# A change to a kernel

A Trainium2 kernel in raw Bass. Each change is traced through the code before it is run; then its result is given, and at the end why.

## The inputs

From the reference program:

~~~python
kernel_name = 'mk_flamingo_gated_d4_seqx_r4_9e7516'
~~~

The reference program's inputs, by name, type and shape:

~~~text
x: float32 [8, 112, 1024]
ctx_4096: float32 [8, 375, 1024]
g_xattn: float32 [4]
g_ffn: float32 [4]
L0_xattn_Wq: float32 [1536, 1024]
L0_xattn_Wk: float32 [384, 1024]
L0_xattn_Wv: float32 [384, 1024]
L0_xattn_Wo: float32 [1024, 1536]
L0_ffn_qweight: int8 [1024, 1024]
L0_ffn_wparams: float32 [1024]
L0_ffn_bias: float32 [1024]
L1_xattn_Wq: float32 [1024, 1024]
L1_xattn_bq: float32 [1024]
L1_xattn_Wk: float32 [1024, 1024]
L1_xattn_bk: float32 [1024]
L1_ffn_Wq: float32 [64, 1024]
L1_ffn_Wr: float32 [48, 64]
L1_ffn_aux_keys: float32 [256, 64]
L1_ffn_aux_values: float32 [256, 1024]
L1_ffn_Wvd: float32 [64, 1024]
L1_ffn_Wvu: float32 [1024, 64]
L1_ffn_Wu1: float32 [256, 1024]
L1_ffn_bu1: float32 [256]
L1_ffn_Wu2: float32 [1, 256]
L1_ffn_bu2: float32 [1]
L1_ffn_gate_w1: float32 []
L1_ffn_gate_bias: float32 []
L1_ffn_log_rel: float32 [256]
L2_xattn_Wq: float32 [1024, 1024]
L2_xattn_Wk: float32 [1024, 256]
L2_xattn_Wv: float32 [1024, 256]
L2_xattn_Wo: float32 [1024, 1024]
L2_ffn_w_gate_up: float32 [8192, 1024]
L2_ffn_w_down: float32 [1024, 4096]
L3_xattn_affine_w: float32 [16]
L3_xattn_affine_b: float32 [1]
L3_ffn_gate_w: float32 [8, 1024]
L3_ffn_lora_A: float32 [8, 64, 1024]
L3_ffn_lora_B: float32 [8, 1024, 64]
~~~

## The kernel

This version passes the check below. Parts that the changes do not touch are left out, as marked.

~~~python
from contextlib import ExitStack
import concourse.bass as bass
from concourse import mybir
F32 = mybir.dt.float32
BF16 = mybir.dt.bfloat16
FP8 = mybir.dt.float8e4
I8 = mybir.dt.int8
U32 = mybir.dt.uint32
ALU = mybir.AluOpType
ACT = mybir.ActivationFunctionType
AX = mybir.AxisListType.X
B, Q, D = 8, 112, 1024
CTX = 375
P = 128
KC = D // P
# ... lines 16 to 21 left out
class Banks:
    def __init__(self, nc, ctx):
        self.tile = [ctx.enter_context(nc.psum_tensor(f"bank{k}", [P, 512], F32)) for k in range(8)]
        self.full = [ctx.enter_context(nc.semaphore(f"bank_full{k}")) for k in range(8)]
        self.free = [ctx.enter_context(nc.semaphore(f"bank_free{k}")) for k in range(8)]
        self.used = [0] * 8
class Turns:
    def __init__(self, banks, order, rounds):
        self.banks, self.at, self.per = banks, {}, [0] * 8
        for name, k in order:
            self.at[name] = (k, self.per[k])
            self.per[k] += 1
        self.start = list(banks.used)
        for k in range(8):
            banks.used[k] += rounds * self.per[k]
    def tile(self, name):
        return self.banks.tile[self.at[name][0]]
    def full(self, name):
        return self.banks.full[self.at[name][0]]
    def free(self, name):
        return self.banks.free[self.at[name][0]]
    def count(self, name, turn):
        k, n = self.at[name]
        return turn * self.per[k] + (self.start[k] + n + 1)
class Scope:
    def __init__(self, nc, ctx, stage):
        self.nc, self.ctx, self.stage = nc, ctx, stage
        self.sems = []
        ctx.callback(self.clear)
    def sb(self, name, shape, dt=F32):
        return self.ctx.enter_context(self.nc.sbuf_tensor(f"{self.stage}_{name}", shape, dt))
    def sem(self, name):
        self.sems.append(self.nc.alloc_semaphore(f"{self.stage}_{name}"))
        return self.sems[-1]
    def clear(self):
        if self.sems:
            self.nc.clear_and_free_semaphores(self.sems)
            self.nc.all_engine_barrier()
class Early:
    def __init__(self, nc, ctx, stage, weights):
        self.weights = weights
        self.sb = {n: ctx.enter_context(nc.sbuf_tensor(f"{stage}_{n}", shape, F32)) for n, (shape, _) in weights.items()}
        self.loaded = {n: nc.alloc_semaphore(f"{stage}_{n}_loaded") for n in weights}
# ... lines 65 to 70 stand in the diff
        self.ident = s.sb("ident", [P, P])
        self.identb = s.sb("identb", [P, P], BF16)
        self.gates = s.sb("gates", [P, 8])
def rows(v, n):
    return v.rearrange("(a d) -> a d", a=1).broadcast_to([n, v.shape[0]])
def fold(w):
    return w.rearrange("(k p) n -> p k n", p=P)
def setup(nc, C, banks, g_xattn, g_ffn, masks):
    with ExitStack() as ctx:
        s = Scope(nc, ctx, "setup")
        loaded = s.sem("loaded")
        block = ctx.enter_context(nc.Block())
        @block.sync
        def _(sp):
            sp.dma_start(C.ident[:], masks["ident"]).then_inc(loaded, 16)
            sp.dma_start(C.gates[:, 0:4], rows(g_xattn, P)).then_inc(loaded, 16)
            sp.dma_start(C.gates[:, 4:8], rows(g_ffn, P)).then_inc(loaded, 16)
        @block.scalar
        def _(act):
            act.wait_ge(loaded, 48)
            act.activation(C.gates[:], C.gates[:], ACT.Tanh)
        @block.vector
        def _(dve):
            dve.wait_ge(loaded, 48)
            dve.tensor_copy(C.identb[:], C.ident[:])
        @block.tensor
        def _(pe):
            for k in range(8):
                pe.sem_inc(banks.free[k], 1)
def stream_x(sp, x, x_in, x_out, x_loaded, x_done, x_stored):
    for s in range(2):
        sp.dma_start(x[:, s, :], x_in[s]).then_inc(x_loaded[s], 16)
    def store(b, p, s):
        sp.wait_ge(x_done, b + 1)
        sp.dma_start(x_out[b], x[:, s, :]).then_inc(x_stored[s], 16)
        sp.wait_ge(x_stored[s], p * 16 + 16)
    with sp.Fori(0, PAIRS - 1) as p:
        for s in range(2):
            store(p * 2 + s, p, s)
            sp.dma_start(x[:, s, :], x_in[p * 2 + (s + 2)]).then_inc(x_loaded[s], 16)
# ... lines 111 to 116 left out
def stream_ahead(sp, x, z, x_in, x_out, x_loaded, z_loaded, x_done, x_stored, z_used):
    for s in range(2):
        sp.dma_start(x[:, s, :], x_in[s]).then_inc(x_loaded[s], 16)
    def pair(p, last):
        if not last:
            for s in range(2):
                sp.wait_ge(*z_used(s, p))
                sp.dma_start(z[:, s, :], x_in[p * 2 + (s + 2)]).then_inc(z_loaded[s], 16)
        for s in range(2):
            sp.wait_ge(x_done, p * 2 + (s + 1))
            sp.dma_start(x_out[p * 2 + s], x[:, s, :]).then_inc(x_stored[s], 16)
            sp.wait_ge(x_stored[s], p * 16 + 16)
            if not last:
                sp.dma_start(x[:, s, :], x_in[p * 2 + (s + 2)]).then_inc(x_loaded[s], 16)
    every_pair(sp, pair)
class Norm:
    def __init__(self, s, n):
        self.stats = s.sb("ln_stats", [Q, n, 2, 6])
        self.mv = s.sb("ln_mv", [Q, n, 2])
        self.std = s.sb("ln_std", [Q, n, 1])
        self.rstd = s.sb("ln_rstd", [Q, n, 1])
        self.var_ready = s.sem("var_ready")
        self.std_ready = s.sem("std_ready")
    def statistics(self, dve, x, i):
        for h in range(2):
            dve.bn_stats(self.stats[:, i, h, :], x[:, h * 512:(h + 1) * 512])
        dve.drain()
        dve.bn_aggr(self.mv[:, i, :], self.stats[:, i, :, :])
        dve.drain()
        dve.tensor_scalar(self.std[:, i, :], self.mv[:, i, 1:2], EPS, None, ALU.add).then_inc(self.var_ready, 1)
# ... lines 147 to 149 left out
    def in_place(self, dve, z, z_loaded, p, z_ready):
# ... lines 151 to 153 left out
        for s in range(2):
            self.scale(dve, z[:, s, :], z[:, s, :], s, p * 2 + s).then_inc(z_ready, 1)
# ... lines 156 to 160 left out
class Nearest:
    def __init__(self, s, tiles, slots, ranks, A, spare=None):
        self.tiles, self.slots, self.ranks, self.A = tiles, slots, ranks, A
        n = len(tiles)
        self.xy, self.here = s.sb("xy", [P, slots, 2, D]), s.sb("here", [P, slots, 2, KC])
        own = [s.sb(f"near_far{i}", [P, 2, D]) for i in range(2 if spare is None else 1)]
        self.work = [t[:] for t in own] + ([] if spare is None else [spare])
        self.top, self.rank = s.sb("top", [P, 2, 8]), s.sb("rank", [P, n, 2, 8], U32)
        self.xy_loaded = [s.sem(f"xy_loaded{i}") for i in range(slots)]
        self.xy_free, self.here_ready, self.sq_ready, self.sq_free, self.rank_ready, self.rank_stored = (
            s.sem(n) for n in ("xy_free", "here_ready", "sq_ready", "sq_free", "rank_ready", "rank_stored"))
# ... lines 172 to 175 left out
    def load(self, sp, b, slot):
        sp.wait_ge(self.xy_free, b + 1)
        sp.dma_start(self.xy[:, slot], self.A["planes"][b].rearrange("(a n) -> a n", a=1).broadcast_to([P, 2 * D])
                     .rearrange("p (c n) -> p c n", c=2)).then_inc(self.xy_loaded[slot], 16)
        sp.dma_start(self.here[:, slot], self.A["points"][b]).then_inc(self.xy_loaded[slot], 16)
# ... lines 181 to 211 left out
    def store(self, eng, b):
        t0, n = self.tiles[0], len(self.tiles)
        eng.wait_ge(self.rank_ready, b + 1)
        eng.dma_start(self.ranks[b][:, t0:t0 + n, :].rearrange("p t k -> p (t k)"), self.rank[:].rearrange("p t a k -> p (t a k)"))\
           .then_inc(self.rank_stored, 16)
    def stored(self, eng):
        eng.wait_ge(self.rank_stored, 16 * B + 16)
# ... lines 219 to 227 left out
def quantised_ffn(nc, C, banks, gate, x_in, x_out, qweightT, wparams, bias, early):
# ... lines 229 to 231 left out
    with ExitStack() as ctx:
        s_ = Scope(nc, ctx, "qffn")
# ... lines 234 to 236 left out
        bi = s_.sb("bias", [Q, D])
# ... lines 238 to 244 left out
        x_loaded = [s_.sem(f"x_loaded{b}") for b in range(B)]
        w_loaded, rows_loaded, w_cast, rows_scaled = (s_.sem(n) for n in ("w_loaded", "rows_loaded", "w_cast", "rows_scaled"))
        var_ready, std_ready, shift_ready, z_ready = (s_.sem(n) for n in ("var_ready", "std_ready", "shift_ready", "z_ready"))
        q_ready, qT_ready, bias_added, x_done, x_stored = (
            s_.sem(n) for n in ("q_ready", "qT_ready", "bias_added", "x_done", "x_stored"))
        turns = Turns(banks, [(("T", b), b % 2) for b in range(B)]
                      + [(("y", b, n), 2 + 2 * (b % 2) + n) for b in range(B) for n in range(2)], 1)
        block = ctx.enter_context(nc.Block())
        @block.sync
        def _(sp):
            sp.dma_start(x[:, 0, :], x_in[0]).then_inc(x_loaded[0], 16)
            sp.dma_start(w8[:].bitcast(U32), fold(qweightT)).then_inc(w_loaded, 16)
            for b in range(1, 3):
                sp.dma_start(x[:, b, :], x_in[b]).then_inc(x_loaded[b], 16)
            sp.dma_start(wp[:], rows(wparams, Q)).then_inc(rows_loaded, 16)
            sp.dma_start(bi[:], rows(bias, Q)).then_inc(rows_loaded, 16)
            for b in range(3, B):
                sp.dma_start(x[:, b, :], x_in[b]).then_inc(x_loaded[b], 16)
            sp.wait_ge(x_loaded[B - 1], 16)
            early.load(sp)
            for b in range(B):
                sp.wait_ge(x_done, b + 1)
                sp.dma_start(x_out[b], x[:, b, :]).then_inc(x_stored, 16)
            sp.wait_ge(x_stored, 16 * B)
        @block.vector
        def _(dve):
            def statistics(b):
                dve.wait_ge(x_loaded[b], 16)
                for h in range(2):
                    dve.bn_stats(stats[:, b, h, :], x[:, b, h * 512:(h + 1) * 512])
                dve.drain()
                dve.bn_aggr(mv[:, b, :], stats[:, b, :, :])
                dve.drain()
                dve.tensor_scalar(std[:, b, :], mv[:, b, 1:2], EPS, None, ALU.add).then_inc(var_ready, 1)
# ... lines 279 to 284 left out
            def quantised(b):
                s = b % 2
                dve.wait_ge(z_ready, b + 1)
# ... lines 288 to 298 left out
            def finished(b):
# ... lines 300 to 307 left out
                dve.tensor_tensor(x[:, b, :], x[:, b, :], y[:], ALU.add).then_inc(x_done, 1)
# ... lines 309 to 384 left out
def turn_rows(pe, C, turns, src, name, s, p, n=2):
# ... lines 386 to 392 left out
def copy_turned(act, turns, dst, name, s, p, ready, n=2):
# ... lines 394 to 399 left out
def project(pe, turns, lhsT, w, name, s, p, n=2):
# ... lines 401 to 407 left out
def plain_attention(nc, C, banks, gate, x_in, x_out, A, nearest, early):
    SCALE = float(D) ** -0.5
    with ExitStack() as ctx:
        s_ = Scope(nc, ctx, "plain")
# ... lines 412 to 420 left out
        points = Nearest(s_, [5, 6, 7], 2, nearest, A)
        norm = Norm(s_, 2)
        wq_loaded, wk_loaded, b_loaded = early.loaded["wq"], early.loaded["wk"], s_.sem("b_loaded")
        x_loaded = [s_.sem(f"x_loaded{i}") for i in range(2)]
        x_stored = [s_.sem(f"x_stored{i}") for i in range(2)]
# ... lines 426 to 428 left out
        z_ready, zT_ready, qT_ready, tT_ready = (s_.sem(n) for n in ("z_ready", "zT_ready", "qT_ready", "tT_ready"))
# ... lines 430 to 435 left out
        turns = Turns(banks, order, PAIRS)
# ... lines 437 to 591 left out
def memory_ffn(nc, C, banks, gate, x_in, x_out, A, early):
    BOT, RDIM, NSLOT, HU = 64, 48, 256, 256
    TAU_LOW, TAU_HIGH, EARLY_EXIT = 0.5, 2.0, 0.05
    with ExitStack() as ctx:
        s_ = Scope(nc, ctx, "mem")
# ... lines 597 to 615 left out
        x_loaded = [s_.sem(f"x_loaded{b}") for b in range(B)]
# ... lines 617 to 620 left out
        z_ready, zT_ready, query_ready, hid_ready, rq_ready, learned_ready, un_ready, gate_ready = (
            s_.sem(n) for n in ("z_ready", "zT_ready", "query_ready", "hid_ready", "rq_ready", "learned_ready", "un_ready", "gate_ready"))
        max_ready, w_ready, wT_ready, v_ready, x_done, x_stored = (
# ... lines 624 to 638 left out
        turns = Turns(banks, order, 1)
# ... lines 640 to 646 left out
        def _(sp):
            def load(b):
                sp.dma_start(x[:, b, :], x_in[b]).then_inc(x_loaded[b], 16)
# ... lines 650 to 668 left out
        def _(pe):
# ... lines 670 to 742 left out
            def values(p):
                t = ("v", p)
                pe.wait_ge(wT_ready, p * 2 + 2)
                pe.wait_ge(turns.free(t), turns.count(t, 0))
                for c in range(2):
                    mm = pe.matmul(turns.tile(t)[0:BOT, 0:2 * Q], av[:, c, :], wT[:, c, :, :], start=(c == 0), stop=(c == 1))
                mm.then_inc(turns.full(t), 1)
# ... lines 750 to 776 left out
        def _(act):
# ... lines 778 to 792 left out
            def hidden(p):
                t = ("hid", p)
                act.wait_ge(turns.full(t), turns.count(t, 0))
                for c in range(2):
                    op = act.activation(hidT[:, p % 2, c, :], turns.tile(t)[:, c * 2 * Q:(c + 1) * 2 * Q], ACT.Gelu_apprx_tanh,
                                        bias=bu1[:, c:c + 1])
# ... lines 799 to 846 left out
        def _(dve):
            gc = C.gates[0:Q, gate:gate + 1]
            def statistics(b):
                dve.wait_ge(x_loaded[b], 16)
                for h in range(2):
                    dve.bn_stats(stats[:, b, h, :], x[:, b, h * 512:(h + 1) * 512])
                dve.drain()
                dve.bn_aggr(mv[:, b, :], stats[:, b, :, :])
# ... lines 855 to 971 left out
def latent_attention(nc, C, banks, gate, x_in, x_out, A, nearest):
# ... lines 973 to 979 left out
    with ExitStack() as ctx:
        s_ = Scope(nc, ctx, "latent")
# ... lines 982 to 992 left out
        points = Nearest(s_, [0, 1, 2, 3, 4], 1, nearest, A, wide[:].rearrange("p (c n) -> p c n", c=2))
        norm = Norm(s_, 1)
        wk_loaded, wv_loaded, wq_loaded, wo_loaded = (s_.sem(n) for n in ("wk_loaded", "wv_loaded", "wq_loaded", "wo_loaded"))
        x_loaded = [s_.sem(f"x_loaded{i}") for i in range(2)]
        x_stored = [s_.sem(f"x_stored{i}") for i in range(2)]
        hT_free, ctx_loaded, passed, y_free = (s_.sem(n) for n in ("hT_free", "ctx_loaded", "passed", "y_free"))
        z_ready, zT_ready, v_ready, kT_ready, qT_ready = (
            s_.sem(n) for n in ("z_ready", "zT_ready", "v_ready", "kT_ready", "qT_ready"))
# ... lines 1001 to 1007 left out
        turns = Turns(banks, order, B)
# ... lines 1009 to 1253 left out
def grouped_attention(nc, C, banks, gate, x_in, x_out, A, wall, scales, codes, early, nearest, numbers):
    HD, QUADS = 32, 8
# ... lines 1256 to 1259 left out
    PLAN = [([("k0", 0, 4)], ["w0"], [("k0", 4, 6)], [("k0", 6, 8), "w1", "o"]),
# ... lines 1261 to 1267 left out
    with ExitStack() as ctx:
        s_ = Scope(nc, ctx, "grouped")
# ... lines 1270 to 1279 left out
        scale, rscale, part = s_.sb("scale", [P, 2, 4]), s_.sb("rscale", [P, 2, 4]), s_.sb("part", [P, 4])
        CH = 114
# ... lines 1282 to 1288 left out
        norm = Norm(s_, 1)
        x_loaded = [s_.sem(f"x_loaded{i}") for i in range(2)]
        x_stored = [s_.sem(f"x_stored{i}") for i in range(2)]
        ctx_loaded = [s_.sem(f"ctx_loaded{i}") for i in range(2)]
        z_loaded = s_.sem("z_loaded")
        z_ready, zT_ready, k_ready, v_ready, q_ready, qT_ready = (
            s_.sem(n) for n in ("z_ready", "zT_ready", "k_ready", "v_ready", "q_ready", "qT_ready"))
        max_ready, exp_ready, sum_ready, probs_ready, pT_ready, last_ready, oT_ready, x_done = (
            s_.sem(n) for n in ("max_ready", "exp_ready", "sum_ready", "probs_ready", "pT_ready", "last_ready", "oT_ready", "x_done"))
        def at(item, g):
# ... lines 1299 to 1320 left out
        for g in range(BEGIN, END):
            first, middle, ahead, last = PLAN[g % QUADS]
# ... lines 1323 to 1345 left out
        turns = Turns(banks, order, 1)
# ... lines 1347 to 1408 left out
        def _(pe):
            for n in ("wk", "wv", "wq", "wo"):
                pe.wait_ge(early.loaded[n], 16)
# ... lines 1412 to 1418 left out
            def do(items, g):
                for item in items:
# ... lines 1421 to 1433 left out
                    elif kind == "k":
                        if n == 0:
                            pe.wait_ge(early.loaded["ctx0"], 16)
# ... lines 1437 to 1441 left out
                    elif kind == "zT":
                        pe.wait_ge(z_ready, n + 1)
# ... lines 1444 to 1486 left out
            for g in range(BEGIN, END):
                first, middle, ahead, last = PLAN[g % QUADS]
# ... lines 1489 to 1500 left out
        def _(act):
# ... lines 1502 to 1557 left out
            for g in range(BEGIN, END):
                first, middle, ahead, last = PLAN[g % QUADS]
# ... lines 1560 to 1578 left out
        def _(dve):
# ... lines 1580 to 1588 left out
            def scaled(u):
                slot, m = u % 2, 4 if u % 3 < 2 else 1
                sc, rs = scale[:, slot, 0:m], rscale[:, slot, 0:m]
                if m == 1:
                    dve.tensor_reduce(sc, part[:], AX, ALU.max)
                    dve.drain()
                divide(dve, sc, rs, 7.0)
                dve.tensor_scalar(sc, sc, 1e-8, None, ALU.max)
                dve.drain()
                dve.reciprocal(rs, sc)
                dve.drain()
                for i in range(4):
                    w = raw[:, slot, i * D:(i + 1) * D]
                    dve.tensor_scalar(w, w, rscale[:, slot, i % m:i % m + 1], MAGIC, ALU.mult, ALU.add)
                dve.drain()
# ... lines 1604 to 1632 left out
            def result(n, i):
                t = ("y", n, i)
                c = slice(i * 512, (i + 1) * 512)
                if i == 0:
                    dve.wait_ge(x_loaded[n % 2], n // 2 * 16 + 16)
                dve.wait_ge(turns.full(t), turns.count(t, 0))
                dve.scalar_tensor_tensor(out=x[:, n % 2, c], in0=turns.tile(t)[0:Q, :], scalar=C.gates[0:Q, gate:gate + 1],
                                         in1=x[:, n % 2, c], op0=ALU.mult, op1=ALU.add).then_inc(turns.free(t), 1)
                if i == 1:
                    dve.drain().then_inc(x_done, 1)
            def numbered():
# ... lines 1644 to 1660 left out
            for g in range(BEGIN, END):
                first, middle, ahead, last = PLAN[g % QUADS]
# ... lines 1663 to 1672 left out
                if r == 0 and b + 1 < B:
                    dve.wait_ge(z_loaded, 16 * (b + 2))
                    norm.statistics(dve, z[:], 0)
                if r == 1 and b + 1 < B:
                    norm.scale(dve, z[:], z[:], 0, b + 1).then_inc(z_ready, 1)
                if r == 0 and b == B:
                    numbered()
                rounded_for(ahead, g)
                rounded_for(last, g)
                if r in (1, 2, 4, 5, 6, 7):
                    u = 3 * b + {1: 3, 2: 3, 4: 4, 5: 4, 6: 5, 7: 5}[r]
                    if 0 <= u < UNITS:
                        if r in (1, 4, 6):
# ... lines 1686 to 1697 stand in the diff
        x, z = s_.sb("x", [Q, 2, D]), s_.sb("z", [Q, D])
        ha, hb = s_.sb("ha", [Q, F]), s_.sb("hb", [Q, F])
        y = s_.sb("y", [Q, 512])
        q, hq = s_.sb("q", [Q, D], BF16), s_.sb("hq", [Q, F], BF16)
# ... lines 1702 to 1706 left out
        norm = Norm(s_, 1)
# ... lines 1708 to 1710 left out
        x_loaded = [s_.sem(f"x_loaded{i}") for i in range(2)]
        x_stored = [s_.sem(f"x_stored{i}") for i in range(2)]
# ... lines 1713 to 1720 left out
        ahead = Turns(banks, order, B)
        turns = Turns(banks, [(("h", i), 4 + i % 2) for i in range(8)], B)
# ... lines 1723 to 1732 left out
        def _(sp):
            sp.dma_start(z[:], x_in[0]).then_inc(z_loaded, 16)
            sp.dma_start(sgu[:], scales[0:16].rearrange("u p r -> p u r")).then_inc(sgu_loaded, 16)
            for i in range(4):
                for u in (2 * i, 8 + 2 * i):
                    sp.dma_start(wgu[:, u:u + 2, :].bitcast(U32), codes[u:u + 2].rearrange("u p w -> p u w"))\
                      .then_inc(gu_loaded[i], 16)
            sp.dma_start(had[:], A["hadamard"]).then_inc(wd_loaded, 16)
            sp.dma_start(sd[:], scales[16:24].rearrange("u p r -> p u r")).then_inc(wd_loaded, 16)
            sp.dma_start(wd[:].bitcast(U32), codes[16:24].rearrange("u p w -> p u w")).then_inc(wd_loaded, 16)
            for s in range(2):
                sp.dma_start(x[:, s, :], x_in[s]).then_inc(x_loaded[s], 16)
            sp.wait_ge(q_ready, 1)
            sp.dma_start(z[:], x_in[1]).then_inc(z_loaded, 16)
            def store(b, slot, turn):
                sp.wait_ge(x_done, b + 1)
                sp.dma_start(x_out[b], x[:, slot, :]).then_inc(x_stored[slot], 16)
                sp.wait_ge(x_stored[slot], turn * 16 + 16)
            def sequence(b, slot, turn, first, gate_up, quantise):
                if quantise:
                    sp.wait_ge(q_ready, b + 2)
                    sp.dma_start(z[:], x_in[b + 2]).then_inc(z_loaded, 16)
                if not first:
# ... lines 1756 to 1761 stand in the diff
        def _(pe):
            def entered(b, slot):
                t = "xT"
                pe.wait_ge(q_ready, b + 1)
                pe.wait_ge(ahead.free(t), ahead.count(t, b))
                o = ahead.tile(t)[:].bitcast(BF16)
                for k in range(KC):
                    mm = pe.transpose(o[:, k * Q:(k + 1) * Q], q[:, k * P:(k + 1) * P], C.identb[0:Q, 0:Q])
                mm.then_inc(ahead.full(t), 1)
                t = "sx"
                pe.wait_ge(ahead.free(t), ahead.count(t, b))
                pe.matmul(ahead.tile(t)[:, 0:Q], sx[:, slot:slot + 1].broadcast_to([Q, P]), C.ident[0:Q, 0:Q], start=True, stop=True)\
                  .then_inc(ahead.full(t), 1)
            def gate_and_up(b, between=lambda j: None):
                pe.wait_ge(qT_ready, b + 1)
                for j in range(STEPS):
                    between(j)
                    for name, u0 in (("g", 0), ("u", 8)):
                        t = (name, j)
                        pe.wait_ge(ahead.free(t), ahead.count(t, b))
# ... lines 1782 to 1788 left out
                        mm.then_inc(ahead.full(t), 1)
# ... lines 1790 to 1818 left out
            def sequence(b, slot, turn, first, gate_up, quantise):
                for i in range(8):
                    t = ("h", i)
                    pe.wait_ge(h_ready, b * STEPS + (i + 1))
# ... lines 1823 to 1844 left out
        def _(act):
            def entered(b):
                act.wait_ge(ahead.full("xT"), ahead.count("xT", b))
                act.copy(qT[:], ahead.tile("xT")[:].bitcast(BF16)[:, 0:KC * Q].rearrange("p (k q) -> p k q", k=KC))\
                   .then_inc(ahead.free("xT"), 1)
                act.wait_ge(ahead.full("sx"), ahead.count("sx", b))
                if not isinstance(b, int) or b > 0:
                    act.wait_ge(gs_ready, b * STEPS)
                act.activation(sxb[:], ahead.tile("sx")[:, 0:Q], ACT.Copy).then_inc(ahead.free("sx"), 1)
                act.drain().then_inc(qT_ready, 1)
            def gate_and_up(b, quantise):
                for j in range(STEPS):
                    if j == STEPS - 1 and quantise:
                        norm.root(act, 0, b + 1)
                    act.wait_ge(gs_ready, b * STEPS + (j + 1))
                    if j >= 2 or not isinstance(b, int) or b > 0:
                        act.wait_ge(h_ready, b * STEPS + (j - 1))
# ... lines 1862 to 1866 left out
                    act.wait_ge(ahead.full(t), ahead.count(t, b))
# ... lines 1868 to 1872 left out
                    op.then_inc(ahead.free(t), 1)
# ... lines 1874 to 1877 left out
            for i in range(2):
                t = ("sd", i)
                act.wait_ge(prep.full(t), prep.count(t, 0))
                act.activation(sdb[:, i * 512:(i + 1) * 512], prep.tile(t)[0:Q, :], ACT.Copy,
                               scale=C.gates[0:Q, gate:gate + 1]).then_inc(prep.free(t), 1)
# ... lines 1883 to 1911 left out
        def _(pool):
            def product(b, j):
                pool.wait_ge(sl_ready, b * STEPS + (j + 1))
                pool.wait_ge(us_ready, b * STEPS + (j + 1))
                pool.tensor_tensor(h[:, G * j:G * j + G, :], sl[:, j % 2], us[:, j % 2], ALU.mult).then_inc(h_ready, 1)
            for j in range(STEPS):
                product(0, j)
            def sequence(b, slot, turn, first, gate_up, quantise):
                if gate_up:
# ... lines 1921 to 1926 stand in the diff
                dve.tensor_reduce(scale, src, AX, ALU.max, apply_absolute_value=True)
                dve.drain()
                divide(dve, scale, rscale, 7.0)
# ... lines 1930 to 1943 left out
            def statistics(b):
                dve.wait_ge(z_loaded, b * 16 + 16)
                norm.statistics(dve, z[:], 0)
            def quantised(b, slot):
                norm.scale(dve, z[:], z[:], 0, b)
                dve.drain()
                if not isinstance(b, int) or b > 0:
                    dve.wait_ge(ahead.full("sx"), ahead.count("sx", b - 1))
                reduced(z[:], sx[:, slot:slot + 1], rsx[:])
                integers(q[:], z[:], rsx[:]).then_inc(q_ready, 1)
            def step(b, j):
# ... lines 1955 to 1957 left out
                dve.wait_ge(ahead.full(t), ahead.count(t, b))
                if j >= 2 or not isinstance(b, int) or b > 0:
                    dve.wait_ge(h_ready, b * STEPS + (j - 1))
                dve.tensor_tensor(gs[:, j % 2], ahead.tile(t)[:, 0:G * Q].rearrange("p (i n) -> p i n", i=G),
                                  sxb[:].unsqueeze(1).broadcast_to([P, G, Q]), ALU.mult).then_inc(ahead.free(t), 1)
# ... lines 1963 to 1978 left out
            def finished(b, slot, turn, i):
                if i == 0:
                    dve.wait_ge(x_loaded[slot], turn * 16 + 16)
# ... lines 1982 to 1991 left out
            def sequence(b, slot, turn, first, gate_up, quantise):
# ... lines 1993 to 2008 left out
                if gate_up:
# ... lines 2010 to 2014 left out
                if quantise:
                    quantised(b + 2, slot)
                if not first:
                    finished(b - 1, 1 - slot, turn + (slot - 1), 1)
# ... lines 2019 to 2025 stand in the diff
    U = B * K
    NE, RANK = 8, 64
    RE = NE * RANK
# ... lines 2029 to 2055 stand in the diff
        shift_ready, z_ready, table_ready, onehot_ready, val_ready = (
            s_.sem(n) for n in ("shift_ready", "z_ready", "table_ready", "onehot_ready", "val_ready"))
        zm_ready, zT_ready, max_ready, prob_ready, h_ready, hT_ready, x_done = (
            s_.sem(n) for n in ("zm_ready", "zT_ready", "max_ready", "prob_ready", "h_ready", "hT_ready", "x_done"))
        def steps(u):
            return [(m, t) for m in range(B) for t in (u - 16 * (m + 1) - 12,) if 0 <= t < 22]
        order, nth = [(("table", 0), 6)], {("points", 0): 0}
        for u in range(ROUNDS):
            b, k = u // K, u % K
# ... lines 2065 to 2074 left out
            for m, t in steps(u):
# ... lines 2076 to 2079 left out
                if t == 7:
                    order += [(("gate", m), 7), (("h", m), 4)]
                if t == 13:
                    order.append((("hT", m, 0), 5))
                if t in (15, 17):
                    i = (t - 15) // 2
                    order.append((("o", m, i), 4 + i))
        turns = Turns(banks, order, 1)
# ... lines 2088 to 2109 stand in the diff
                t = ("table", b)
                pe.wait_ge(z_ready, b + 1)
                pe.wait_ge(turns.free(t), turns.count(t, 0))
                for a in range(NA):
                    mm = pe.matmul(turns.tile(t)[0:CH, a * R:(a + 1) * R], z[:, b % 2, a * CH:(a + 1) * CH], wsel[:], start=True, stop=True)
                mm.then_inc(turns.full(t), 1)
            def looked(u):
                b, k = u // K, u % K
# ... lines 2118 to 2120 left out
                pe.wait_ge(onehot_ready, u + 1)
# ... lines 2122 to 2146 left out
                for k in ks:
                    mm = pe.matmul(turns.tile(t)[0:Q, 0:n], lhsT[:, k, :], w(k), start=(k == 0), stop=(k == lhsT.shape[1] - 1))
                if ks[-1] == lhsT.shape[1] - 1:
                    mm.then_inc(turns.full(t), 1)
# ... lines 2151 to 2157 stand in the diff
                    pe.wait_ge(zT_ready, m + 1)
                    part_of(("gate", m), zT, lambda k: gT[:, k, :], list(range(KC)), NE)
                if 7 <= t < 11:
                    part_of(("h", m), zT, lambda k: aT[:, k, :], [2 * (t - 7), 2 * (t - 7) + 1], RE)
# ... lines 2162 to 2170 left out
            pe.wait_ge(wsel_ready, 1)
# ... lines 2172 to 2185 left out
        def _(act):
            def turned(i):
# ... lines 2188 to 2192 left out
                if i % 4 == 3:
# ... lines 2194 to 2196 left out
                    act.dma_start(flat_dram[b % 2], flat[:, b % 2].rearrange("a n k -> a (n k)")).then_inc(flat_stored, 16)
# ... lines 2198 to 2201 left out
            def scaled(out, src, i, n, ready):
                act.wait_ge(shift_ready, n + 1)
                act.activation(out, src, ACT.Identity, bias=shift[:, i, :], scale=norm.rstd[:, i, :]).then_inc(ready, 1)
            def experts(m, t):
                i, n = 2 + m % 2, nth["experts", m]
# ... lines 2207 to 2213 stand in the diff
                    act.wait_ge(max_ready, m + 1)
                    act.activation(prob[:], turns.tile(("gate", m))[0:Q, 0:NE], ACT.Exp, bias=nmax[:]).then_inc(turns.free(("gate", m)), 1)
                    act.drain().then_inc(prob_ready, 1)
                if t == 14:
# ... lines 2218 to 2238 stand in the diff
                    norm.root(act, (b + 1) % 2, nth["points", b + 1])
# ... lines 2240 to 2253 stand in the diff
                dve.drain()
                dve.scalar_tensor_tensor(out=shift[:, i, :], in0=norm.mv[:, i, 0:1], scalar=-1.0, in1=norm.rstd[:, i, :],
                                         op0=ALU.mult, op1=ALU.mult)
                dve.drain().then_inc(shift_ready, 1)
            def split(b):
# ... lines 2259 to 2261 left out
                dve.tensor_scalar(table[0:CH].rearrange("p (r a) -> p a r", a=NA), turns.tile(t)[0:CH, 0:RA].rearrange("p (a r) -> p a r", a=NA),
                                  bias[0:CH], None, ALU.add).then_inc(turns.free(t), 1)
                dve.drain()
                dve.tensor_copy(part[0][0:CH, s], table[0:CH])
                dve.drain()
                dve.tensor_tensor(rest[0:CH], table[0:CH], part[0][0:CH, s], ALU.subtract)
                dve.drain()
                dve.tensor_copy(part[1][0:CH, s], rest[0:CH])
                dve.drain()
                dve.tensor_tensor(part[2][0:CH, s], rest[0:CH], part[1][0:CH, s], ALU.subtract)
                dve.drain().then_inc(table_ready, 1)
            def marked(u):
# ... lines 2274 to 2280 stand in the diff
                b, k = u // K, u % K
                t = ("look", u)
                if k % 4 == 0 and b >= 1:
                    v = ("turn", 4 * (b - 1) + k // 4)
                    dve.wait_ge(turns.full(v), turns.count(v, 0))
                dve.wait_ge(turns.full(t), turns.count(t, 0))
                dve.tensor_reduce(val[:, k].rearrange("p r t -> p t r"), turns.tile(t)[:, 0:KC * RA].rearrange("p (t r a) -> p t r a", t=KC, r=R),
                                  AX, ALU.max).then_inc(turns.free(t), 1)
                dve.drain().then_inc(val_ready, 1)
            def update(b):
# ... lines 2291 to 2297 stand in the diff
                dve.drain()
            def weighed(m):
                dve.wait_ge(prob_ready, m + 1)
                dve.tensor_reduce(both[:], prob[:], AX, ALU.add)
# ... lines 2302 to 2321 left out
            def experts(m, t):
# ... lines 2323 to 2327 left out
                if t == 8:
                    g = ("gate", m)
                    dve.wait_ge(turns.full(g), turns.count(g, 0))
                    dve.tensor_reduce(nmax[:], turns.tile(g)[0:Q, 0:NE], AX, ALU.max, negate=True).then_inc(max_ready, 1)
                if t == 10:
                    weighed(m)
                if t == 11:
                    g = ("h", m)
                    dve.wait_ge(turns.full(g), turns.count(g, 0))
                    dve.tensor_tensor(h[:].rearrange("q (e r) -> q e r", e=NE), turns.tile(g)[0:Q, :].rearrange("q (e r) -> q e r", e=NE),
                                      w8[:].unsqueeze(2).broadcast_to([Q, NE, RANK]), ALU.mult).then_inc(turns.free(g), 1)
                    dve.drain().then_inc(h_ready, 1)
                if t in (18, 20):
# ... lines 2341 to 2357 stand in the diff
            dve.wait_ge(numbered, 1)
            marked(0)
            marked(1)
            split(0)
            for u in range(ROUNDS):
                b, k = u // K, u % K
# ... lines 2364 to 2367 left out
                if k == 2 and b + 1 < B:
                    dve.wait_ge(x_loaded[b + 1], 16)
# ... lines 2370 to 2385 left out
def layout(a):
# ... lines 2387 to 2397 left out
    out["L1_ffn_WrT"] = np.concatenate([out["L1_ffn_WrT"], np.zeros((64, P - 48), np.float32)], axis=1)
    out["L0_ffn_qweightT"] = np.ascontiguousarray(out["L0_ffn_qweightT"]).view(np.uint32)
    out["ctxT"] = a["ctx_4096"].transpose(0, 2, 1)
    gu = out.pop("L2_ffn_w_gate_up").reshape(16, 4, P, D).transpose(0, 2, 1, 3).reshape(16, P, 4 * D)
    out["L2_weights"] = np.concatenate([gu, out.pop("L2_ffn_w_down").reshape(8, P, 4 * D)])
    out["planes"] = a["ctx_4096"][:, 0:2].reshape(B, 2 * D)
    out["points"] = a["ctx_4096"][:, 0:2].reshape(B, 2, KC, P).transpose(0, 3, 1, 2)
    order = [16 * (m // 4) + 4 * j + m % 4 for m in range(8) for j in range(4)]
    out["L2_xattn_Wq"] = a["L2_xattn_Wq"].reshape(D, 32, 32)[:, order].reshape(D, D)
# ... lines 2407 to 2413 stand in the diff
        out[name] = a[name].reshape(1)
    h = np.ones((1, 1), np.float32)
    while len(h) < P:
# ... lines 2417 to 2427 stand in the diff
        banks = Banks(nc, ctx)
        C = Consts(nc, ctx)
        setup(nc, C, banks, A["g_xattn"], A["g_ffn"], A)
        def dram(name, shape, dt=F32):
            return nc.dram_tensor(name, shape, dt, kind="Internal").ap()
        def early(ctx, stage, more={}, **weights):
            return Early(nc, ctx, stage, {**more, **{n: ([P, A[w].shape[0] // P, A[w].shape[1]], fold(A[w])) for n, w in weights.items()}})
        idx = dram("nearest", (B, P, KC, 16), U32)
        numbers = dram("numbers", (B, 2, P, P), BF16)
        scales, codes = dram("scales", (24, P, 4)), dram("codes", (24, P, 1024), U32)
        x = [x_in] + [dram(f"x_{n}", (B, Q, D)) for n in range(1, 7)]
        latent_attention(nc, C, banks, 0, x[0], x[1], A, idx)
        with ExitStack() as two:
            plain = early(two, "plain", wq="L1_xattn_WqT", wk="L1_xattn_Wk")
            quantised_ffn(nc, C, banks, 4, x[1], x[2], A["L0_ffn_qweightT"], A["L0_ffn_wparams"], A["L0_ffn_bias"], plain)
            plain_attention(nc, C, banks, 1, x[2], x[3], A, idx, plain)
        with ExitStack() as two:
            grouped = early(two, "grouped", {"ctx0": ([P, KC, CTX], A["ctxT"][0].rearrange("(k p) n -> p k n", p=P))},
# ... lines 2446 to 2453 stand in the diff
    from concourse.bass_utils import run_bass_kernel_spmd
    nc = bacc.Bacc("TRN2", target_bir_lowering=False, num_devices=1)
    arrays = layout({name: np.asarray(inputs[name]) for name in NAMES})
    A = {n: nc.dram_tensor(n, v.shape, mybir.dt.from_np(v.dtype), kind="ExternalInput").ap() for n, v in arrays.items()}
# ... lines 2458 to 2460 left out
~~~

## The check

Each version is built for the chip and then run in the instruction-level simulator with its race detector on. The run must end, and the outputs must be finite and agree with the reference within bounds. A version can fail by a data race, a semaphore race, a deadlock, NaN or inf, wrong values, a read of memory that it has not written, or a refusal by the build. The simulator fills memory that was never written with NaN and refuses most reads of bytes that still belong to an earlier tile.

## Change 1, to the kernel above

~~~diff
--- before.py
+++ after.py
@@ -65,6 +65,23 @@
     def load(self, eng):
         for n, (_, source) in self.weights.items():
             eng.dma_start(self.sb[n][:], source).then_inc(self.loaded[n], 16)
+class GatherBuffers:
+    def __init__(self, nc, ctx, numbers, A):
+        self.numbers, self.A = numbers, A
+        self.whole = ctx.enter_context(nc.sbuf_tensor("gather_whole", [P, 16, 4096], FP8))
+        flat = self.whole[:].rearrange("p u n -> p (u n)")
+        self.spread = flat[:, 0:32768].bitcast(BF16).rearrange("p (c n) -> p c n", c=4)
+        self.aT = flat[:, 32768:49152].bitcast(F32).rearrange("p (k n) -> p k n", k=KC)
+        self.bT = flat[:, 49152:65536].bitcast(F32).rearrange("p (k n) -> p k n", k=4)
+        self.first_loaded = [nc.alloc_semaphore(f"gather_first_loaded{c}") for c in range(4)]
+        self.weights_loaded = nc.alloc_semaphore("gather_weights_loaded")
+    def load_spread(self, eng, b, c, loaded):
+        for w, r0, n in ((0, 0, 114), (1, 114, 9)):
+            eng.dma_start(self.spread[r0:r0 + n, c, :], self.numbers[b, w, 32 * c:32 * (c + 1), :].rearrange("r c -> (r c)")
+                          .rearrange("(a n) -> a n", a=1).broadcast_to([n, 4 * D])).then_inc(loaded, 16)
+    def load_weights(self, eng):
+        eng.dma_start(self.aT, fold(self.A["L3_lora_AT"])).then_inc(self.weights_loaded, 16)
+        eng.dma_start(self.bT, fold(self.A["L3_lora_BT"])).then_inc(self.weights_loaded, 16)
 class Consts:
     def __init__(self, nc, ctx):
         s = Scope(nc, ctx, "const")
@@ -1686,12 +1703,12 @@
                             measured(u)
                         else:
                             scaled(u)
-def hadamard_ffn(nc, C, banks, gate, x_in, x_out, A, scales, codes):
+def hadamard_ffn(nc, C, banks, gate, x_in, x_out, A, scales, codes, gather, early):
     F, NF, STEPS = 4096, 32, 8
     G = NF // STEPS
     with ExitStack() as ctx:
         s_ = Scope(nc, ctx, "ffn")
-        wgu, wd = s_.sb("wgu", [P, 16, F], FP8), s_.sb("wd", [P, 8, F], FP8)
+        wgu, wd = gather.whole, s_.sb("wd", [P, 8, F], FP8)
         sgu, sd = s_.sb("sgu", [P, 16, 4]), s_.sb("sd", [P, 8, 4])
         had = s_.sb("had", [P, P])
         sdb = s_.sb("sdb", [Q, D])
@@ -1756,6 +1773,8 @@
                     store(b - 1, 1 - slot, turn + (slot - 1))
                     if gate_up:
                         sp.dma_start(x[:, 1 - slot, :], x_in[b + 1]).then_inc(x_loaded[1 - slot], 16)
+                if gate_up and not quantise:
+                    early.load(sp)
             rounds(sp, sequence)
             store(B - 1, 1, PAIRS - 1)
         @block.tensor
@@ -1921,6 +1940,11 @@
                     for j in range(STEPS):
                         product(b + 1, j)
             rounds(pool, sequence)
+            t = ("u", STEPS - 1)
+            pool.wait_ge(ahead.full(t), ahead.count(t, B - 1))
+            for c in range(4):
+                gather.load_spread(pool, 0, c, gather.first_loaded[c])
+            gather.load_weights(pool)
         @block.vector
         def _(dve):
             def reduced(src, scale, rscale, unit=None):
@@ -2019,7 +2043,7 @@
             rounds(dve, sequence)
             for i in range(2):
                 finished(B - 1, 1, PAIRS - 1, i)
-def gather_experts(nc, C, banks, gate, gate_ffn, x_in, x_out, A, numbers):
+def gather_experts(nc, C, banks, gate, gate_ffn, x_in, x_out, A, gather, early):
     K, R, CH = 16, Q // 16, 114
     NA = -(-D // CH)
     RA, ROWS, AR = R * NA, CH + NA, KC * R
@@ -2029,27 +2053,31 @@
     ROUNDS = U + 12 + 22
     with ExitStack() as ctx:
         s_ = Scope(nc, ctx, "points")
-        x, z = s_.sb("x", [Q, B, D]), s_.sb("z", [Q, 2, NA * CH])
+        s_.sems += early.loaded.values()
+        rest_x, z = s_.sb("x", [Q, B - 1, D]), s_.sb("z", [Q, 2, NA * CH])
+        x = [early.sb["x0"][:]] + [rest_x[:, b, :] for b in range(B - 1)]
+        consts = early.sb["consts"]
+        wcol, sel = consts[0:Q, 0:1], consts[0:Q, 1:1 + R]
+        count, penalty, bias = consts[:, 8:9], consts[:, 9:9 + RA], consts[:, 72:73]
         norm = Norm(s_, 4)
         shift = s_.sb("shift", [Q, 4, 1])
-        wcol, sel, wsel = s_.sb("wcol", [Q, 1]), s_.sb("sel", [Q, R]), s_.sb("wsel", [Q, R])
-        bias, count, penalty = s_.sb("bias", [P, 1]), s_.sb("count", [P, 1]), s_.sb("penalty", [P, RA])
+        wsel = s_.sb("wsel", [Q, R])
         table, rest = s_.sb("table", [P, RA]), s_.sb("rest", [P, RA])
         part = [s_.sb(f"part{i}", [P, 2, RA], BF16) for i in range(3)]
-        spread, onehot = s_.sb("spread", [P, 4, 4 * D], BF16), s_.sb("onehot", [P, 3, D], BF16)
+        spread, onehot = gather.spread, s_.sb("onehot", [P, 3, D], BF16)
         val = s_.sb("val", [P, K, R, KC])
         flat = s_.sb("flat", [AR, 2, P, K])
         back = s_.sb("back", [P, 2, KC, Q])
         flat_dram = nc.dram_tensor("flat", (2, AR, P * K), F32, kind="Internal").ap()
-        gT, aT, bT = s_.sb("gT", [P, KC, NE]), s_.sb("aT", [P, KC, RE]), s_.sb("bT", [P, RE // P, D])
+        gT, aT, bT = early.sb["gT"], gather.aT, gather.bT
         zm, zT = s_.sb("zm", [Q, D]), s_.sb("zT", [P, KC, Q])
         prob, best, w8, hit = (s_.sb(n, [Q, NE]) for n in ("prob", "best", "w8", "hit"))
         place, placef, number = s_.sb("place", [Q, 8], U32), s_.sb("placef", [Q, 8]), s_.sb("number", [Q, NE])
         nmax, both = s_.sb("nmax", [Q, 1]), s_.sb("both", [Q, 1])
         h, hT = s_.sb("h", [Q, RE]), s_.sb("hT", [P, RE // P, Q])
-        consts_loaded, wsel_ready, numbered = s_.sem("consts_loaded"), s_.sem("wsel_ready"), s_.sem("numbered")
-        weights_loaded = s_.sem("weights_loaded")
-        x_loaded = [s_.sem(f"x_loaded{b}") for b in range(B)]
+        wsel_ready, numbered = s_.sem("wsel_ready"), s_.sem("numbered")
+        x_loaded = [early.loaded["x0"]] + [s_.sem(f"x_loaded{b}") for b in range(1, B)]
+        s_.sems += [*gather.first_loaded, gather.weights_loaded]
         spread_loaded = [s_.sem(f"spread_loaded{c}") for c in range(4)]
         back_loaded = [s_.sem(f"back_loaded{i}") for i in range(2)]
         flat_ready, flat_stored, x_stored, zeroed = (s_.sem(n) for n in ("flat_ready", "flat_stored", "x_stored", "zeroed"))
@@ -2088,22 +2116,14 @@
         block = ctx.enter_context(nc.Block())
         @block.sync
         def _(sp):
-            sp.dma_start(x[:, 0, :], x_in[0]).then_inc(x_loaded[0], 16)
-            for b in range(B):
+            for b in range(1, B):
                 for c in range(4):
-                    if b >= 1:
-                        sp.wait_ge(onehot_ready, (b - 1) * K + 4 * (c + 1))
-                    for w, r0, n in ((0, 0, CH), (1, CH, NA)):
-                        sp.dma_start(spread[r0:r0 + n, c, :], numbers[b, w, 32 * c:32 * (c + 1), :].rearrange("r c -> (r c)")
-                                     .rearrange("(a n) -> a n", a=1).broadcast_to([n, 4 * D])).then_inc(spread_loaded[c], 16)
+                    sp.wait_ge(onehot_ready, (b - 1) * K + 4 * (c + 1))
+                    gather.load_spread(sp, b, c, spread_loaded[c])
         @block.gpsimd
         def _(pool):
             pool.iota(number[:], pattern=[[1, NE]], base=0, channel_multiplier=0,
                       allow_small_or_imprecise_dtypes=True).then_inc(numbered, 1)
-            pool.wait_ge(onehot_ready, 6)
-            pool.dma_start(aT[:], fold(A["L3_lora_AT"])).then_inc(weights_loaded, 16)
-            pool.dma_start(gT[:], fold(A["L3_ffn_gate_wT"])).then_inc(weights_loaded, 16)
-            pool.dma_start(bT[:], fold(A["L3_lora_BT"])).then_inc(weights_loaded, 16)
         @block.tensor
         def _(pe):
             def tabled(b):
@@ -2151,7 +2171,8 @@
             def experts(m, t):
                 if t == 5:
                     if m == 0:
-                        pe.wait_ge(weights_loaded, 48)
+                        pe.wait_ge(early.loaded["gT"], 16)
+                        pe.wait_ge(gather.weights_loaded, 32)
                     pe.wait_ge(zm_ready, m + 1)
                     turn_rows(pe, C, turns, zm, "zT", m, 0)
                 if t == 7:
@@ -2207,7 +2228,7 @@
                 if t == 0:
                     norm.root(act, i, n)
                 if t == 3:
-                    scaled(zm[:], x[:, m, :], i, n, zm_ready)
+                    scaled(zm[:], x[m], i, n, zm_ready)
                 if t == 6:
                     copy_turned(act, turns, zT, "zT", m, 0, zT_ready)
                 if t == 9:
@@ -2218,21 +2239,16 @@
                     copy_turned(act, turns, hT, "hT", m, 0, hT_ready, n=1)
                 if t == 21:
                     act.wait_ge(x_done, m + 1)
-                    act.dma_start(x_out[m], x[:, m, :]).then_inc(x_stored, 16)
-            act.dma_start(wcol[:], A["L3_xattn_affine_w"]).then_inc(consts_loaded, 16)
-            act.dma_start(sel[:], A["row_mask"]).then_inc(consts_loaded, 16)
-            act.dma_start(bias[:], rows(A["L3_xattn_affine_b"], P)).then_inc(consts_loaded, 16)
-            act.dma_start(count[:], A["count"]).then_inc(consts_loaded, 16)
-            act.dma_start(penalty[:], A["penalty"]).then_inc(consts_loaded, 16)
+                    act.dma_start(x_out[m], x[m]).then_inc(x_stored, 16)
             norm.root(act, 0, 0)
             act.wait_ge(zeroed, 1)
-            scaled(z[:, 0, 0:D], x[:, 0, :], 0, 0, z_ready)
+            scaled(z[:, 0, 0:D], x[0], 0, 0, z_ready)
             for b in (1, 2):
-                act.dma_start(x[:, b, :], x_in[b]).then_inc(x_loaded[b], 16)
+                act.dma_start(x[b], x_in[b]).then_inc(x_loaded[b], 16)
             for u in range(ROUNDS):
                 b, k = u // K, u % K
                 if k == 0 and b + 3 < B:
-                    act.dma_start(x[:, b + 3, :], x_in[b + 3]).then_inc(x_loaded[b + 3], 16)
+                    act.dma_start(x[b + 3], x_in[b + 3]).then_inc(x_loaded[b + 3], 16)
                 if k % 4 == 1 and 1 < u <= U + 1:
                     turned(u // 4 - 1)
                 if k == 3 and b + 1 < B:
@@ -2240,14 +2256,14 @@
                 if k == 5 and 1 <= b <= B:
                     back_load(b - 1)
                 if k == 6 and b + 1 < B:
-                    scaled(z[:, (b + 1) % 2, 0:D], x[:, b + 1, :], (b + 1) % 2, nth["points", b + 1], z_ready)
+                    scaled(z[:, (b + 1) % 2, 0:D], x[b + 1], (b + 1) % 2, nth["points", b + 1], z_ready)
                 for m, t in steps(u):
                     experts(m, t)
             act.wait_ge(x_stored, 16 * B)
         @block.vector
         def _(dve):
             def statistics(b, i):
-                norm.statistics(dve, x[:, b, :], i)
+                norm.statistics(dve, x[b], i)
             def shifted(i, n):
                 dve.wait_ge(norm.std_ready, n + 1)
                 dve.reciprocal(norm.rstd[:, i, :], norm.std[:, i, :])
@@ -2274,7 +2290,7 @@
                 b, k = u // K, u % K
                 c = k // 4
                 if k % 4 == 0:
-                    dve.wait_ge(spread_loaded[c], 32 * b + 32)
+                    dve.wait_ge(gather.first_loaded[c] if b == 0 else spread_loaded[c], 32 * max(b, 1))
                 dve.tensor_scalar(onehot[0:ROWS, u % 3], spread[0:ROWS, c, k % 4 * D:(k % 4 + 1) * D], count[0:ROWS], None, ALU.is_equal)\
                    .then_inc(onehot_ready, 1)
             def kept(u):
@@ -2291,7 +2307,7 @@
                 for i in range(2):
                     t = ("back", b, i)
                     dve.wait_ge(turns.full(t), turns.count(t, 0))
-                    xs = x[:, b, :].rearrange("f (q j) -> f j q", j=KC)[:, 4 * i:4 * i + 4, :]
+                    xs = x[b].rearrange("f (q j) -> f j q", j=KC)[:, 4 * i:4 * i + 4, :]
                     dve.scalar_tensor_tensor(out=xs, in0=turns.tile(t)[0:Q, :].rearrange("f (j q) -> f j q", j=4),
                                              scalar=C.gates[0:Q, gate:gate + 1], in1=xs, op0=ALU.mult, op1=ALU.add)\
                        .then_inc(turns.free(t), 1)
@@ -2341,17 +2357,17 @@
                     g = ("o", m, (t - 18) // 2)
                     c = slice((t - 18) * 256, (t - 18) * 256 + 512)
                     dve.wait_ge(turns.full(g), turns.count(g, 0))
-                    dve.tensor_tensor(x[:, m, c], turns.tile(g)[0:Q, :], x[:, m, c], ALU.add).then_inc(turns.free(g), 1)
+                    dve.tensor_tensor(x[m][:, c], turns.tile(g)[0:Q, :], x[m][:, c], ALU.add).then_inc(turns.free(g), 1)
                     if t == 20:
                         dve.drain().then_inc(x_done, 1)
-            dve.memset(z[:], 0.0)
+            dve.memset(z[:, :, D:NA * CH], 0.0)
             for i in range(3):
                 dve.memset(part[i][:], 0.0)
             dve.drain().then_inc(zeroed, 1)
-            dve.wait_ge(consts_loaded, 80)
-            dve.tensor_scalar(wsel[:], sel[:], wcol[:], None, ALU.mult).then_inc(wsel_ready, 1)
+            dve.wait_ge(early.loaded["consts"], 16)
+            dve.tensor_scalar(wsel[:], sel, wcol, None, ALU.mult).then_inc(wsel_ready, 1)
             for s in range(2):
-                dve.tensor_copy(part[0][:, s], penalty[:])
+                dve.tensor_copy(part[0][:, s], penalty)
             dve.wait_ge(x_loaded[0], 16)
             statistics(0, 0)
             shifted(0, 0)
@@ -2407,7 +2423,6 @@
     out["L2_xattn_Wo"] = a["L2_xattn_Wo"].reshape(32, 32, D)[order].reshape(D, D)
     out["L3_lora_AT"] = out.pop("L3_ffn_lora_A").reshape(512, D).T
     out["L3_lora_BT"] = out.pop("L3_ffn_lora_B").transpose(0, 2, 1).reshape(512, D)
-    out["L3_xattn_affine_w"] = np.repeat(a["L3_xattn_affine_w"], 7).reshape(Q, 1)
     for name in ("L1_xattn_bq", "L1_xattn_bk", "L1_ffn_bu1", "L1_ffn_Wu2"):
         out[name] = a[name].reshape(-1, P).T
     for name in ("L1_ffn_gate_w1", "L1_ffn_gate_bias"):
@@ -2417,11 +2432,15 @@
         h = np.block([[h, h], [h, -h]]).astype(np.float32)
     out["ident"] = np.eye(P, dtype=np.float32)
     out["hadamard"] = h
-    out["row_mask"] = (np.arange(Q)[:, None] % 7 == np.arange(7)[None, :]).astype(np.float32)
-    rows_ = np.arange(P)
-    out["count"] = np.where(rows_ < 114, rows_, rows_ - 114).astype(np.float32).reshape(P, 1)
-    out["penalty"] = np.where((rows_[:, None] >= 114) & (rows_[:, None] - 114 != np.arange(63)[None, :] % 9), -2.0 ** 120, 0.0)\
-        .astype(np.float32)
+    at = np.arange(P)
+    consts = np.zeros((P, 73), np.float32)
+    consts[:Q, 0] = np.repeat(a["L3_xattn_affine_w"], 7)
+    consts[:Q, 1:8] = at[:Q, None] % 7 == np.arange(7)
+    consts[:, 8] = np.where(at < 114, at, at - 114)
+    consts[:, 9:72] = np.where((at[:, None] >= 114) & (at[:, None] - 114 != np.arange(63) % 9), -2.0 ** 120, 0.0)
+    consts[:, 72] = out.pop("L3_xattn_affine_b")[0]
+    out.pop("L3_xattn_affine_w")
+    out["L3_gather_consts"] = consts
     return {n: np.ascontiguousarray(v) for n, v in out.items()}
 def program(nc, A, x_in, x_out):
     with ExitStack() as ctx:
@@ -2446,8 +2465,12 @@
                             wk="L2_xattn_Wk", wv="L2_xattn_Wv", wq="L2_xattn_Wq", wo="L2_xattn_Wo")
             memory_ffn(nc, C, banks, 5, x[3], x[4], A, grouped)
             grouped_attention(nc, C, banks, 2, x[4], x[5], A, A["L2_weights"], scales, codes, grouped, idx, numbers)
-        hadamard_ffn(nc, C, banks, 6, x[5], x[6], A, scales, codes)
-        gather_experts(nc, C, banks, 3, 7, x[6], x_out, A, numbers)
+        with ExitStack() as two:
+            gather = GatherBuffers(nc, two, numbers, A)
+            points = early(two, "points", {"x0": ([Q, D], x[6][0]), "consts": ([P, 73], A["L3_gather_consts"]),
+                                           "gT": ([P, KC, 8], fold(A["L3_ffn_gate_wT"]))})
+            hadamard_ffn(nc, C, banks, 6, x[5], x[6], A, scales, codes, gather, points)
+            gather_experts(nc, C, banks, 3, 7, x[6], x_out, A, gather, points)
 def kernel(**inputs):
     import numpy as np
     import concourse.bacc as bacc
~~~

### Trace

1. The diff, hunk by hunk.
- `GatherBuffers` is new. It holds one FP8 tensor `gather_whole` [128,16,4096] with views `spread`, `aT`, `bT`, semaphores `first_loaded[0..3]` and `weights_loaded`, and two load helpers.
- `hadamard_ffn`: `wgu` becomes `gather.whole`. SP gets `early.load(sp)`. Pool gets a wait, four `load_spread` calls and `load_weights`.
- `gather_experts`: `x` becomes a list of APs (x0 early, seven in `rest_x`). Constants come from one [128,73] tensor, and `spread`, `aT`, `bT`, `gT` from the shared or early buffers. Waits are renamed.
- SP in that stage starts at b=1. Pool loses its three weight DMAs, and ACT loses five constant DMAs.
- The DVE wait in `marked` changes, the memset of `z` shrinks, and `consts_loaded` becomes `early.loaded["consts"]`.
- `layout` packs the constants. `program` opens a new ExitStack around both stages.

2. Do the views fit? Per partition `whole` has 16*4096 = 65536 bytes. `spread` takes 0:32768, which is 16384 bf16 = 4*4096. `aT` takes 32768:49152, which is 4096 fp32 = 8*512. `bT` takes 49152:65536, which is 4096 fp32 = 4*1024. The views are disjoint, the starts are multiples of 4, and the shapes equal the old `[P, 4, 4*D]`, `[P, KC, RE]`, `[P, RE // P, D]`.

3. Does Pool overwrite `wgu` while PE still reads it? Pool ends with `pool.wait_ge(ahead.full(t), ahead.count(t, B - 1))`, t = ("u",7). PE walks j = 0..7 and, for each j, `("g", 0), ("u", 8)`, so ("u",7) of b=7 is the last group over the gate/up weights. Its increment sits on the matmul (`mm.then_inc(ahead.full(t), 1)`). The Trainium skill's tensor-engine page states that matmuls start and complete in program order and that an increment on the last one is sound. The down projection has its own `wd`. The body at 1782 to 1788 is left out, but the names g/u and u0 = 0/8 span the 16 units.

4. Is the wait value met only by that group? `count` gives 7*per + start + n + 1 on that bank's semaphore. `turns` is built after `ahead`, with its start already past all of `ahead`'s rounds, so its increments cannot stand in. Pool's last products also already wait for `us_ready`. The value is reached at b=7, since `gate_and_up` for 7 runs during sequence 6. No deadlock arises: PE's progress does not depend on anything after Pool's products.

5. Were the code loads into `wgu` finished before Pool's DMAs? SP loads them with `gu_loaded[i]`. Whoever waits is in lines left out, but the passing PE cannot read them unwaited, and Pool's wait follows PE's last read.

6. When is x0 fetched? `if gate_up and not quantise: early.load(sp)`. `quantise` fetches row b+2 and `gate_up` row b+1, so the pair (True, False) fits b=6 only; `rounds` itself is left out. Has x_6[0] landed? At b=1, `store(0, 0, 0)` writes `x_out[0]` and waits `x_stored[0] >= 16`. SP has long passed it at b=6. The full 16 means landed, so the DRAM read-after-write is closed. Stores for rows 6 and 7 touch other rows.

7. Is `numbers` complete when Pool reads it in the previous stage? It is written in grouped attention, whose scope clears its semaphores and runs `nc.all_engine_barrier()` at its end. The waiting lines are not printed. The old read also came after that stage, from SP with no wait of its own on the writers, so it too relied on completion there.

8. DMAs in flight across the stage boundary: the hadamard scope clears only its own `sems`. `first_loaded`, `weights_loaded` and `early.loaded` are allocated outside and enter `s_.sems` of the points scope. Their targets live in `two`, which outlives both stages, so no later tensor is placed over them.

9. Spread counts. `load_spread` issues two DMAs, +32 per c. For b=0, `first_loaded[c]` is waited at 32*max(0,1) = 32. For b=1, `spread_loaded[c]` needs 32 and SP's first b adds 32. For b=7 it needs 224, and seven loads give 224. Can b=2's partial increments satisfy b=1's wait? SP first waits `onehot_ready >= 16 + 4(c+1)`, and those one-hots come after DVE's wait for 32. For b=1 the overwrite waits for 4(c+1), i.e. after the last b=0 read of chunk c. Rows 0..113 and 114..122 cover ROWS = 123.

10. Removed blocks and their waits. Pool's `onehot_ready, 6` only delayed the weight loads into separate tensors. The 48 on `weights_loaded` becomes 16 on `early.loaded["gT"]` plus 32 for aT and bT, two DMAs of 16 each. PE waits for both at m=0, t=5, before gate (t=7) and h (t=7..10), and before bT's use at t≥15. The 80 on `consts_loaded` becomes 16 on one DMA. DVE waits before `wsel`, `penalty`, and later `bias` and `count`. PE gets `wsel` through `wsel_ready`.

11. The `x` list. `x_loaded[0]` is the early semaphore, waited by DVE before `statistics(0, 0)`. ACT reads x[0] after `shift_ready`, which is downstream of it. Rows 1, 2 and b+3 go to `rest_x[:, b-1]` with their own semaphores, 1..7. Column slices `x[m][:, c]` are [112,512], as before.

12. Memset: NA*CH = 9*114 = 1026, so columns 1024:1026 of both slots are zeroed. Is 0:1024 written before `tabled` reads it? ACT's `scaled(z[:, b % 2, 0:D] ...)` writes it and raises `z_ready`, for which PE waits with b+1. The pad is ordered by DVE's drain, `zeroed`, then ACT's wait.

13. Host layout. Column 0 is w repeated 7 times (16*7 = 112), 1:8 sel, 8 count, 9:72 penalty (63 = RA), 72 bias. The kernel slices match. The affine bias was 1-D for `rows`, so `[0]` is a scalar. The pop of `affine_w` needs it in `out`; that dict's start is left out, but `affine_b` came from it with no special line.

14. Space. Hadamard stage growth is 4096 + 292 + 256 = 4644 bytes. The printed tensors (65536+32768+256+128+512+4096+8192+4096+32768+2048+2048+8192) make 160640. The rest is mostly in unseen lines, so no total can be formed; a guess is roughly 35 KB more, below the roughly 208 KiB usable. In the points stage the former tensors only moved.

15. Legality. Pool touches only DRAM and SBUF with DMAs that do not transpose, so SWDGE is allowed. The `wcol`, `count` and `bias` scalars are [P,1] fp32. Semaphore names such as `points_x0_loaded` do not collide with `points_x_loaded1`.

16. Weighing: every moved read keeps a full-count wait. The riskiest new access is Pool's write of `spread`/`aT`/`bT` over the FP8 weights, closed by the wait on `ahead.full(("u", 7))` at B-1. The residual risk is space and the unprinted `rounds`. The forecast is that the version will pass.

Verdict before the run: it passes the check (chance of passing: 85 in 100).

### Result

The version passed the check. It also gave the right result on a Trainium2 chip.

## Why change 1 passed

A near version produced NaN or inf:

~~~text
NonfiniteError: x_6 has 114688 nan elements, 100%
~~~

From that version to this one (the hunks that bear on the fault; 5 others are left out):

~~~diff
--- before.py
+++ after.py
@@ -1760,5 +1760,4 @@
             for s in range(2):
                 sp.dma_start(x[:, s, :], x_in[s]).then_inc(x_loaded[s], 16)
-            early.load(sp)
             sp.wait_ge(q_ready, 1)
             sp.dma_start(z[:], x_in[1]).then_inc(z_loaded, 16)
@@ -1775,4 +1774,6 @@
                     if gate_up:
                         sp.dma_start(x[:, 1 - slot, :], x_in[b + 1]).then_inc(x_loaded[1 - slot], 16)
+                if gate_up and not quantise:
+                    early.load(sp)
             rounds(sp, sequence)
             store(B - 1, 1, PAIRS - 1)
~~~

The easiest place to break is the early fetch of `x[6][0]`, a DRAM row that the hadamard stage itself writes. In this version `early.load(sp)` stands in `sequence` under `if gate_up and not quantise:`. By the flags' uses that is the turn b = 6. SP's `store(0, 0, 0)` ran in turn b = 1 and held SP at `sp.wait_ge(x_stored[slot], turn * 16 + 16)`. The Trainium skill's DMA page says the data has landed once the full 16 is reached.

The near version called `early.load(sp)` before `sp.wait_ge(q_ready, 1)`, ahead of every store to `x_out`. Its load of `x0` read a row nobody had written. The message counts 114688 NaN elements in `x_6`, and 112 * 1024 = 114688, exactly one batch row and 100% of what was read.

The rule comes from the check's statement (unwritten memory holds NaN), the message and the code. The five hunks left out are not judged here, and the effect of the move alone was not run.

The other risk, Pool writing over the FP8 weights, is closed by `pool.wait_ge(ahead.full(t), ahead.count(t, B - 1))` on ("u", 7), raised by the matmul group itself.

The trace in hindsight. Step 6 decided it: it asked whether `x_6[0]` had landed and closed this with SP's own wait of 16 in the first store. No step's conclusion is shown false, but one reason in step 4 is. Recounts agree: 32 and 224 for the spread waits, 65536 bytes for the views, 4644 bytes of growth, 160640 bytes for the printed tensors.

Step 4's reason that the increments of `turns` cannot stand in because its start lies past `ahead`'s rounds is wrong: `start` shifts only the values that are waited for, and on a shared bank every increment raises the same semaphore. The conclusion needs the bank of ("u", 7) to be apart from banks 4 and 5 of `turns`, and the `order` that would show it is left out. Steps 3, 5, 6 and 7 also rest on left-out lines (the matmul body, the `gu_loaded` waits, `rounds`, the writers of `numbers`), and step 14's "roughly 35 KB more" is a guess. The pass settles space and the existence of `affine_w` in `out`; the chip run gave the right result too.

To carry over. When a load for the next stage is hoisted into the stage that produces its source, find the store of exactly that DRAM row and check that the store's full completion count has been waited for before the load, by the issuing queue itself or by an engine whose later signal or barrier the issuing queue has passed.
